# A change to a kernel

A Trainium2 kernel in raw Bass. Each change is traced through the code before it is run; then its result is given, and at the end why.

## The inputs

From the reference program:

~~~python
kernel_name = 'mk_adaln_d1_jaxref_r4_6be65d'
~~~

The reference program's inputs, by name, type and shape:

~~~text
L0_attn_x: float32 [2, 2048, 256]
L0_attn_Wq: float32 [256, 256]
L0_attn_Wk: float32 [256, 256]
L0_attn_Wv: float32 [256, 256]
L0_attn_Wo: float32 [256, 256]
L0_ffn_w1s: float32 [256, 1024]
L0_ffn_w2s: float32 [256, 1024]
L0_ffn_w3s: float32 [1024, 256]
L0_ffn_W1: float32 [8, 256, 1024]
L0_ffn_W2: float32 [8, 256, 1024]
L0_ffn_W3: float32 [8, 1024, 256]
L0_ffn_Wg: float32 [256, 8]
L0_c: float32 [2, 256]
L0_wmod: float32 [256, 1536]
~~~

## The kernel

This version passes the check below. Parts that the changes do not touch are left out, as marked.

~~~python
import concourse.bass as bass
from concourse import mybir
from contextlib import ExitStack
# ... lines 4 to 10 stand in the diff
ACT = mybir.ActivationFunctionType
AX = mybir.AxisListType
ds = bass.ds
P = 128
B, S, D = 2, 2048, 256
T = B * S
KD = D // P
H, HD = 16, 16
F = 1024
KF = F // P
E = 8
CHUNKS = T // P
TILE = 256
SUB = TILE // P
STEPS = T // TILE
TILES_MAX = T // TILE + E
# ... lines 27 to 34 stand in the diff
    def __init__(self, eng, sem, passed=0):
        self.eng, self.sem, self.passed, self.n = eng, sem, passed, 0
    def __call__(self, ins):
        ins.then_inc(self.sem, 1)
        self.n += 1
    def wait(self):
        self.eng.wait_ge(self.sem, self.passed + self.n)
    def step(self, ins):
        self(ins)
        self.wait()
class Tensors:
    def __init__(self, nc, stack):
        self.nc, self.stack = nc, stack
    def sb(self, name, shape, dtype=F32):
        return self.stack.enter_context(self.nc.sbuf_tensor(name, shape, dtype))
    def ps(self, name, shape):
        return self.stack.enter_context(self.nc.psum_tensor(name, shape, F32))
    def sem(self, name):
        return self.stack.enter_context(self.nc.semaphore(name))
# ... lines 54 to 60 left out
        last = nc.gpsimd.tensor_tensor(y, y, t, ALU.mult)
# ... lines 62 to 66 left out
def setup(nc, g, dram):
    with ExitStack() as stack:
        t = Tensors(nc, stack)
        cond = t.sb("cond", [P, KD, B])
        cond_e = t.sb("cond_e", [P, KD, B])
        cond_silu = t.sb("cond_silu", [P, KD, B])
# ... lines 73 to 79 stand in the diff
        row_ps = t.ps("row_ps", [P, 2, 512])
# ... lines 81 to 88 stand in the diff
                sp.dma_start(cond[:], dram["c"].rearrange("(k p) b -> p k b", p=P)).then_inc(cond_in, 16)
                sp.dma_start(wmod[:], dram["wmod"].rearrange("(k p) n -> p k n", p=P)).then_inc(wmod_in, 16)
                for i, w in enumerate(("wq", "wk", "wv")):
                    sp.dma_start(wqkv[:, :, i * D:(i + 1) * D],
                                 dram[w].rearrange("(k p) n -> p k n", p=P)).then_inc(wq_in, 16)
                sp.dma_start(g.wo[:], dram["wo"].rearrange("(k p) n -> p k n", p=P)).then_inc(wo_in, 16)
# ... lines 95 to 104 stand in the diff
                        n = min(10, SORTED // P - a)
# ... lines 106 to 112 stand in the diff
                nc.gpsimd.memset(zeros[:], 0.0).then_inc(zeroed, 1)
                order(nc.gpsimd.memset(g.ident[:], 0.0))
                order(nc.gpsimd.memset(g.mask[:], 0.0))
# ... lines 116 to 122 left out
                    pattern=[[-1, P]], channel_multiplier=1))
                order(nc.gpsimd.tensor_copy(g.identb[:], g.ident[:]))
# ... lines 125 to 135 stand in the diff
                                out=prev, in_=prev, compare_op=ALU.is_gt, fill=MASKED, base=0,
# ... lines 137 to 140 left out
                order.wait()
            @block.scalar
            def _(act):
                act.wait_ge(cond_in, 16)
                nc.scalar.activation(cond_e[:], cond[:], ACT.Exp, scale=-1.0).then_inc(act_done, 1)
                act.wait_ge(wq_in, 48)
                nc.scalar.activation(g.wqkv_hi[:, :, 0:D], wqkv[:, :, 0:D], ACT.Copy,
                                     scale=HD ** -0.5).then_inc(act_done, 1)
                nc.scalar.activation(g.wqkv_hi[:, :, D:3 * D], wqkv[:, :, D:3 * D], ACT.Copy).then_inc(act_done, 1)
            @block.vector
            def _(dve):
# ... lines 152 to 156 left out
                nc.vector.tensor_copy(
                    cond_wide[:], cond_silu[:].unsqueeze(3).broadcast_to([P, KD, B, P])).then_inc(silu_done, 1)
# ... lines 159 to 169 left out
                dve.wait_ge(row_used, B)
                order.wait()
# ... lines 172 to 178 left out
                order(nc.vector.scalar_tensor_tensor(
                    g.wqkv_lo[:, :, 0:D], wqkv[:, :, 0:D], HD ** -0.5, g.wqkv_hi[:, :, 0:D].bitcast(F32),
# ... lines 181 to 187 stand in the diff
                pe.wait_ge(silu_done, 1)
# ... lines 189 to 203 left out
def project(nc, g, dram):
    with ExitStack() as stack:
        t = Tensors(nc, stack)
        xn = t.sb("xn", [P, 2, SUB, D])
        h_t = t.sb("h_t", [P, 2, KD, TILE])
# ... lines 209 to 216 stand in the diff
        minus_half_var = t.sb("minus_half_var", [P, 2, SUB])
        guess = t.sb("guess", [P, 2, SUB], I32)
        rstd = t.sb("rstd", [P, 2, SUB])
        newt = t.sb("newt", [P, 2, SUB])
        h_ps = t.ps("h_ps", [P, KD, TILE])
        qk_ps = t.ps("qk_ps", [P, 2, 2, 512])
        v_ps = t.ps("v_ps", [P, 2, SUB, D])
        x_in = [t.sem(f"x_in{u}") for u in range(2)]
# ... lines 225 to 231 stand in the diff
            with eng.Fori(0, STEPS // 2 - 2) as k:
# ... lines 233 to 239 left out
        with nc.Block() as block:
            @block.sync
            def _(sp):
# ... lines 243 to 250 left out
                def body(n, u, k, last):
                    if inside(last, 4):
                        sp.wait_ge(x_in[u], 16 * (k + 2))
                        load(n + 4, u, k)
# ... lines 255 to 261 stand in the diff
                for u in range(2):
                    sp.wait_ge(qk_out[u], 16 * (STEPS // 2 + 1))
                    sp.wait_ge(v_out[u], 16 * (STEPS // 2 + 1))
# ... lines 265 to 277 stand in the diff
                    rsqrt(nc, order, rstd[:, u], guess[:, u], minus_half_var[:, u], newt[:, u],
# ... lines 279 to 282 left out
                    per = find_rstd(m, m % 2, m * per)
# ... lines 284 to 299 stand in the diff
                def evacuate_h(m, u, batch):
                    act.wait_ge(s["h_transposed"], m + 1)
                    for kd in range(KD):
# ... lines 303 to 305 left out
                        last_ins = nc.scalar.activation(h_hi[:, u, kd], h_ps[:, kd], ACT.Identity, bias=sh, scale=sc)
                    last_ins.then_inc(s["hi_ready"], 1)
                evacuate_h(0, 0, 0)
                def body(n, u, k, last):
                    if inside(last, 1):
                        evacuate_h(n + 1, 1 - u, (n + 1) // (STEPS // B))
                    act.wait_ge(s["qk_done"], n + 1)
                    act.wait_ge(qk_out[u], 16 * (k + 1))
                    for half in range(2):
                        last_ins = nc.scalar.activation(
                            qk[:, u, 0, 2 * half:2 * half + 2].rearrange("p m t -> p (m t)"),
                            qk_ps[:, u, half], ACT.Copy)
# ... lines 318 to 327 stand in the diff
                def take_stats(m, u, k, passed):
                    order = OwnOrder(dve, s["dve_own"], passed)
# ... lines 330 to 333 left out
                    order.wait()
# ... lines 335 to 337 left out
                    order.wait()
# ... lines 339 to 344 left out
                def normalise(m, u):
                    dve.wait_ge(s["rstd_ready"], m + 1)
                    for c in range(SUB):
                        last_ins = nc.vector.tensor_scalar(
                            xn[:, u, c], g.x[:, ds(m * SUB + c, 1), :].rearrange("p a d -> p (a d)"),
                            mean_var[:, u, c, 0:1], rstd[:, u, c:c + 1], ALU.subtract, ALU.mult)
                    last_ins.then_inc(s["xn_ready"], 1)
                def rest_of_h(m, u):
                    dve.wait_ge(s["hi_ready"], m + 1)
                    nc.vector.tensor_tensor(h_lo[:, u], h_t[:, u], h_hi[:, u].bitcast(F32),
                                            ALU.subtract).then_inc(s["lo_ready"], 1)
# ... lines 356 to 361 left out
                def body(n, u, k, last):
                    if inside(last, 1):
                        rest_of_h(n + 1, 1 - u)
                    if inside(last, 2):
                        dve.wait_ge(s["h_transposed"], n + 1)
# ... lines 367 to 369 left out
                    dve.wait_ge(s["qk_hi"], n + 1)
                    for half in range(2):
                        last_ins = nc.vector.tensor_tensor(
# ... lines 373 to 385 stand in the diff
                def transpose_h(m, u):
                    pe.wait_ge(s["xn_ready"], m + 1)
                    for kd in range(KD):
                        for c in range(SUB):
                            last_ins = nc.tensor.transpose(h_ps[:, kd, c * P:(c + 1) * P],
                                                           xn[:, u, c, kd * P:(kd + 1) * P], g.ident[:])
                    last_ins.then_inc(s["h_transposed"], 1)
                transpose_h(0, 0)
                def body(n, u, k, last):
# ... lines 395 to 397 left out
                    pe.wait_ge(s["qk_split"], n + 1)
                    for m in range(4):
# ... lines 400 to 406 stand in the diff
                                            [(h_hi[:, u, kd, cols], h_lo[:, u, kd, cols],
                                              g.wqkv_hi[:, kd, 2 * D:3 * D], g.wqkv_lo[:, kd, 2 * D:3 * D])
                                             for kd in range(KD)], None)
                    last_ins.then_inc(s["v_done"], 1)
# ... lines 411 to 416 left out
        last = nc.tensor.matmul(out, l_hi, r_hi, start=False, stop=(i == n - 1))
# ... lines 418 to 420 left out
def attend(nc, g, dram):
    with ExitStack() as stack:
# ... lines 423 to 436 stand in the diff
        mean_var = t.sb("mean_var2", [P, 2])
# ... lines 438 to 442 left out
        xn = t.sb("xn2", [P, D])
# ... lines 444 to 457 stand in the diff
        s = {n: t.sem("a_" + n) for n in names}
        LOADS = 9
        def chunks(eng, body, epilogue=None):
            body(0, 0, 0, True, False)
            body(1, 1, 0, False, False)
            with eng.Fori(1, CHUNKS // 2 - 1) as k:
                for u in range(2):
                    body(2 * k + u, u, k, False, False)
            body(CHUNKS - 2, 0, CHUNKS // 2 - 1, False, False)
            body(CHUNKS - 1, 1, CHUNKS // 2 - 1, False, True)
            if epilogue:
                epilogue(CHUNKS, 0)
        with nc.Block() as block:
            @block.sync
            def _(sp):
# ... lines 473 to 481 left out
                def store_h(c, u):
                    sp.wait_ge(s["h_ready"], c)
                    sp.dma_start(dram["h_rows"][ds(c * P - P, P), :], h[:, 1 - u, :]).then_inc(h_out[1 - u], 16)
                load(0, 0)
                load(1, 1)
                def body(c, u, k, first, last):
                    if not first:
                        store_h(c, u)
                    if not isinstance(c, int) or c + 2 < CHUNKS:
                        sp.wait_ge(s["pv_done"], 8 * c + 8 + 2)
                        load(c + 2, u)
                chunks(sp, body, store_h)
                for u in range(2):
# ... lines 495 to 502 stand in the diff
                OWN = 13
                def after(c, u):
                    order = OwnOrder(pool, s["pool_own"], (c - 1) * OWN)
# ... lines 506 to 512 left out
                    nc.gpsimd.tensor_tensor(
                        h[:, 1 - u], h_mul[:], g.shift_b[:, ds(batch, 1), :].rearrange("p a d -> p (a d)"),
                        ALU.add).then_inc(s["h_ready"], 1)
                    assert order.n == OWN
                chunks(pool, lambda c, u, k, first, last: None if first else after(c, u), after)
# ... lines 518 to 538 stand in the diff
                        n = 8 * c + p
                        if not (last and p == PAIRS - 1):
# ... lines 541 to 575 stand in the diff
                    x = g.x[:, ds(c - 1, 1), :].rearrange("p a d -> p (a d)")
# ... lines 577 to 584 stand in the diff
                    order.wait()
                    apart(nc, g)
                    order.step(nc.vector.bn_aggr(mean_var[:], stats[:]))
                    order(nc.vector.tensor_scalar(minus_half_var[:], mean_var[:, 1:2], EPS, -0.5, ALU.add, ALU.mult))
                    order.step(nc.vector.tensor_scalar(var[:], mean_var[:, 1:2], EPS, None, ALU.add))
                    nc.vector.tensor_scalar(guess[:], var[:].bitcast(I32), 1, -1, ALU.logical_shift_right,
                                            ALU.bitwise_xor).then_inc(s["guess_ready"], 1)
                def normalise(c):
                    dve.wait_ge(s["rstd_ready"], c)
                    x = g.x[:, ds(c - 1, 1), :].rearrange("p a d -> p (a d)")
                    nc.vector.tensor_scalar(xn[:], x, mean_var[:, 0:1], rstd[:, 0:1], ALU.subtract,
                                            ALU.mult).then_inc(s["xn_ready"], 1)
# ... lines 597 to 641 stand in the diff
                    last_ins.then_inc(s["scored"], 1)
                def transpose_probs(n, p):
                    pe.wait_ge(s["exp_done"], n + 1)
                    for i in range(2):
                        for w in range(2):
# ... lines 647 to 671 stand in the diff
                def project_att(c):
                    pe.wait_ge(s["att_t_ready"], c)
                    for kd in range(KD):
                        last_ins = nc.tensor.matmul(wo_ps[:, D:2 * D], att_t[:, kd], g.wo[:, kd],
                                                    start=(kd == 0), stop=(kd == KD - 1))
# ... lines 677 to 695 stand in the diff
                        n = 8 * c + p
                        if p == 1 and not first:
                            transpose_att(c)
                        if p == 3 and not first:
# ... lines 700 to 712 stand in the diff
                    transpose_att(c)
                    project_att(c)
                    transpose_h(c, u)
                    route_h(c)
                chunks(pe, body, epilogue)
def route(nc, g, dram):
    with ExitStack() as stack:
# ... lines 720 to 725 left out
        sums = t.sb("count_sums", [P, 2, CHUNKS, E])
# ... lines 727 to 732 left out
        raw_in, hi_done, lo_done, eight_ready, chosen, ranked, own = (
            t.sem("r_" + n) for n in ("raw_in", "hi_done", "lo_done", "eight_ready", "chosen", "ranked", "own"))
        with nc.Block() as block:
# ... lines 736 to 740 left out
            def _(act):
                for i in range(3):
                    act.wait_ge(raw_in, 48)
                    cols = slice(i * KD * F, (i + 1) * KD * F)
                    nc.scalar.activation(g.w_hi[:, 0, cols], g.raw[:, cols], ACT.Copy).then_inc(hi_done, 1)
            @block.gpsimd
            def _(pool):
# ... lines 748 to 750 left out
                for i in range(3):
                    pool.wait_ge(hi_done, i + 1)
                    cols = slice(i * KD * F, (i + 1) * KD * F)
                    nc.gpsimd.tensor_tensor(g.w_lo[:, 0, cols], g.raw[:, cols], g.w_hi[:, 0, cols].bitcast(F32),
                                            ALU.subtract).then_inc(lo_done, 1)
                pool.wait_ge(lo_done, 3)
# ... lines 757 to 806 left out
            def _(pe):
# ... lines 808 to 810 left out
                nc.tensor.matmul(count_ps[:, 0:CHUNKS * E], g.ones[:], flat, start=True, stop=True).then_inc(ranked, 1)
# ... lines 812 to 818 left out
def experts(nc, g, dram):
    with ExitStack() as stack:
# ... lines 821 to 832 left out
        h_ps = t.ps("e_h_ps", [P, KD, TILE])
# ... lines 834 to 837 left out
        s = {n: t.sem("e_" + n) for n in names}
        def tiles(eng, body, before=None):
# ... lines 840 to 843 left out
            def expert(e, slot, more):
                first = eng.value_load(g.bounds[0:1, ds(e, 1)], min_val=STEPS, max_val=STEPS + TILES_MAX - 1)
# ... lines 846 to 860 left out
        with nc.Block() as block:
            @block.sync
            def _(sp):
# ... lines 864 to 866 left out
                def body(i, slot, nxt, routed, last):
                    snap = (lambda v: v) if isinstance(i, int) else (lambda v: sp.snap(sp.to_reg(v)))
# ... lines 869 to 921 left out
            def _(act):
# ... lines 923 to 925 left out
                def body(i, slot, nxt, routed, last):
# ... lines 927 to 937 left out
                    if routed:
                        act.wait_ge(s["y_done"], i + 1)
                        act.wait_ge(s["y_out"], 16 * i)
                        nc.scalar.activation(y[:], y_ps[:, :, 0:D], ACT.Copy).then_inc(s["y_used"], 1)
# ... lines 942 to 944 left out
            def _(dve):
                def rest_of_h(i):
                    dve.wait_ge(s["h_hi_ready"], i + 1)
                    nc.vector.tensor_tensor(h_lo[:], h_ps[:], h_hi[:].bitcast(F32), ALU.subtract).then_inc(s["h_ready"], 1)
                def body(i, slot, nxt, routed, last):
                    def low(j):
                        dve.wait_ge(s["a_hi_done"], KF * i + j + 1)
                        nc.vector.tensor_tensor(a_lo[:, j], a[:, j % 3], a_hi[:, j].bitcast(F32),
                                                ALU.subtract).then_inc(s["a_ready"], 1)
# ... lines 954 to 963 left out
                    if not routed:
# ... lines 965 to 972 left out
                        nc.vector.tensor_tensor(x, x, gated[:], ALU.add).then_inc(s["gated_ready"], 1)
# ... lines 974 to 976 left out
            def _(pe):
                def transpose_h(i):
# ... lines 979 to 983 left out
                    ins.then_inc(s["h_transposed"], 1)
# ... lines 985 to 1012 left out
def combine(nc, g, dram):
    with ExitStack() as stack:
# ... lines 1015 to 1018 left out
        out = [t.sem(f"c_out{u}") for u in range(2)]
        fetched = [t.sem(f"c_fetched{u}") for u in range(2)]
        index_ready, used, ready, own = (t.sem("c_" + n) for n in ("index_ready", "used", "ready", "own"))
        with nc.Block() as block:
            @block.gpsimd
            def _(pool):
                pool.sem_inc(used, 2)
                with pool.Fori(0, CHUNKS // 2) as k:
                    for u in range(2):
# ... lines 1028 to 1030 left out
                        nc.gpsimd.tensor_copy(index[:, u], g.slots[:, ds(c, 1)]).then_inc(index_ready, 1)
# ... lines 1032 to 1038 left out
            def _(dve):
                with dve.Fori(0, CHUNKS // 2) as k:
                    for u in range(2):
# ... lines 1042 to 1044 left out
                        nc.vector.tensor_tensor(gated[:, u], routed[:, u],
                                                flat(g.gate_b[:, ds(c // (CHUNKS // B), 1), :]), ALU.mult).then_inc(used, 1)
                        dve.wait_ge(used, c + 3)
                        x = flat(g.x[:, ds(c, 1), :])
                        nc.vector.tensor_tensor(x, x, gated[:, u], ALU.add).then_inc(ready, 1)
            @block.sync
            def _(sp):
                with sp.Fori(0, CHUNKS // 2) as k:
                    for u in range(2):
                        c = 2 * k + u
                        sp.wait_ge(ready, c + 1)
                        sp.dma_start(dram["out"][ds(c * P, P), :],
                                     g.x[:, ds(c, 1), :].rearrange("p a d -> p (a d)")).then_inc(out[u], 16)
                for u in range(2):
                    sp.wait_ge(out[u], 16 * (CHUNKS // 2))
class Globals:
    def __init__(self, t):
        self.x = t.sb("x_res", [P, CHUNKS, D])
        self.ident = t.sb("ident", [P, P])
        self.before = t.sb("before", [P, P])
        self.ones = t.sb("ones", [P, P])
        self.magic = t.sb("magic", [P, SUB], I32)
        self.three_halves = t.sb("three_halves", [P, SUB])
        self.logits = t.sb("logits", [P, CHUNKS, E])
        self.scrap = t.sb("scrap", [P, 5])
# ... lines 1070 to 1077 stand in the diff
        self.wg = t.sb("wg_sb", [P, KD, E])
        self.shift_a = t.sb("shift_a", [P, B, KD])
# ... lines 1080 to 1083 left out
    def for_experts(self, t):
        self.slots = t.sb("slots", [P, CHUNKS], U32)
        self.bounds = t.sb("bounds", [P, E + 1], I32)
        self.w_hi = t.sb("w_hi", [P, 2, 3 * KD * F], F32R)
# ... lines 1088 to 1094 stand in the diff
    with ExitStack() as stack:
        g = Globals(Tensors(nc, stack))
# ... lines 1097 to 1129 left out
~~~

## The check

Each version is built for the chip and then run in the instruction-level simulator with its race detector on. The run must end, and the outputs must be finite and agree with the reference within bounds. A version can fail by a data race, a semaphore race, a deadlock, NaN or inf, wrong values, a read of memory that it has not written, or a refusal by the build. The simulator fills memory that was never written with NaN and refuses most reads of bytes that still belong to an earlier tile.

## Change 1, to the kernel above

~~~diff
--- before.py
+++ after.py
@@ -4,7 +4,6 @@
 F32 = mybir.dt.float32
 F32R = mybir.dt.float32r
 BF16 = mybir.dt.bfloat16
-F16 = mybir.dt.float16
 I32 = mybir.dt.int32
 U32 = mybir.dt.uint32
 ALU = mybir.AluOpType
@@ -27,8 +26,7 @@
 SORTED = (TILES_MAX + 1) * TILE
 EPS = 1e-5
 MASKED = -1e30
-VROW = 50
-VCOLS = 3 * HD + 1
+VROW = HD + 1
 PAIRS = H // 2
 RSQRT_MAGIC = 0x5F3759DF + 1
 class OwnOrder:
@@ -73,7 +71,7 @@
         cond_wide = t.sb("cond_wide", [P, KD, B, P])
         wmod = t.sb("wmod", [P, KD, 6 * D])
         wqkv = t.sb("wqkv", [P, KD, 3 * D])
-        zeros = t.sb("zeros", [P, 10, D])
+        zeros = g.zeros
         sign = t.sb("gate_sign", [P, B, D])
         size = t.sb("gate_size", [P, B, D])
         col_ps = t.ps("col_ps", [P, 512])
@@ -81,8 +79,9 @@
         cond_in, wmod_in, wq_in, wo_in = (t.sem(n) for n in ("cond_in", "wmod_in", "wq_in", "wo_in"))
         act_done, col_done, row_done, row_used = (
             t.sem(n) for n in ("s_act_done", "s_col_done", "s_row_done", "s_row_used"))
-        silu_done, dve_own, pool_own, zeroed, zero_out = (
-            t.sem(n) for n in ("silu_done", "s_dve_own", "s_pool_own", "zeroed", "zero_out"))
+        silu_done, dve_own, pool_own, zeroed = (
+            t.sem(n) for n in ("silu_done", "s_dve_own", "s_pool_own", "zeroed"))
+        pad_out, zero_out = g.pad_out, g.zero_out
         with nc.Block() as block:
             @block.sync
             def _(sp):
@@ -95,10 +94,9 @@
                 sp.dma_start(g.wg[:], dram["wg"].rearrange("(k p) n -> p k n", p=P)).then_inc(wo_in, 16)
                 sp.wait_ge(zeroed, 1)
                 sp.dma_start(dram["qk"].rearrange("a f t -> (a f) t")[:, 0:P].rearrange("(m p) t -> p m t", p=P),
-                             zeros[:, 0:4, :].rearrange("p a (c t) -> p (a c) t", t=P)).then_inc(zero_out, 16)
+                             zeros[:, 0:4, :].rearrange("p a (c t) -> p (a c) t", t=P)).then_inc(pad_out, 16)
                 sp.dma_start(dram["v"][0:P, :],
-                             zeros[:, 0:2, :].rearrange("p a b -> p (a b)")[:, 0:H * VROW // 2].bitcast(BF16)
-                             ).then_inc(zero_out, 16)
+                             zeros[:, 0:2, :].rearrange("p a b -> p (a b)")[:, 0:H * VROW]).then_inc(pad_out, 16)
                 for name in ("h_sorted", "y_sorted"):
                     rows = dram[name].rearrange("(a p) d -> p a d", p=P)
                     for a in range(0, SORTED // P, 10):
@@ -106,7 +104,7 @@
                         sp.dma_start(rows[:, a:a + n, :], zeros[:, 0:n, :]).then_inc(zero_out, 16)
                 sp.wait_ge(cond_in, 16)
                 sp.wait_ge(wo_in, 32)
-                sp.wait_ge(zero_out, 16 * (2 + 2 * -(-SORTED // P // 10)))
+                sp.wait_ge(pad_out, 32)
             @block.gpsimd
             def _(pool):
                 order = OwnOrder(pool, pool_own)
@@ -125,11 +123,11 @@
                 order(nc.gpsimd.affine_select(
                     out=g.before[:], in_=g.before[:], compare_op=ALU.is_gt, fill=0.0, base=0,
                     pattern=[[1, P]], channel_multiplier=-1))
-                for m in range(16):
+                for m in range(2):
                     for head in range(2):
                         prev = g.mask[:, m, head * 256:head * 256 + P]
                         own = g.mask[:, m, head * 256 + P:head * 256 + 2 * P]
-                        if m % (S // TILE) == 0:
+                        if m == 0:
                             order(nc.gpsimd.memset(prev, MASKED))
                         else:
                             order(nc.gpsimd.affine_select(
@@ -181,7 +179,6 @@
                     ALU.mult, ALU.subtract))
                 order(nc.vector.tensor_tensor(g.wqkv_lo[:, :, D:3 * D], wqkv[:, :, D:3 * D],
                                               g.wqkv_hi[:, :, D:3 * D].bitcast(F32), ALU.subtract))
-                order(nc.vector.memset(g.v_ones[:], 1.0))
                 order.wait()
             @block.tensor
             def _(pe):
@@ -209,8 +206,7 @@
         h_hi = t.sb("h_hi", [P, 2, KD, TILE], F32R)
         h_lo = t.sb("h_lo", [P, 2, KD, TILE], F32R)
         qk = t.sb("qk_hilo", [P, 2, 2, 4, TILE], F32R)
-        v_rows = t.sb("v_rows", [P, 2, SUB, H, VROW], BF16)
-        v_rest = t.sb("v_rest", [P, 2, SUB, D])
+        v_rows = t.sb("v_rows", [P, 2, SUB, H, VROW])
         stats = t.sb("stats", [P, 2, SUB, 6])
         mean_var = t.sb("mean_var", [P, 2, SUB, 2])
         var = t.sb("var", [P, 2, SUB])
@@ -225,7 +221,7 @@
         qk_out = [t.sem(f"qk_out{u}") for u in range(2)]
         v_out = [t.sem(f"v_out{u}") for u in range(2)]
         names = ("guess_ready", "rstd_ready", "xn_ready", "h_transposed", "hi_ready", "lo_ready",
-                 "qk_done", "v_done", "qk_hi", "v_0", "v_1", "qk_split", "v_rest_ready", "v_split", "dve_own",
+                 "qk_done", "v_done", "qk_hi", "qk_split", "v_ready", "ones_ready", "dve_own",
                  "pool_own")
         s = {n: t.sem("p_" + n) for n in names}
         def steps(eng, body):
@@ -255,7 +251,7 @@
                     sp.wait_ge(s["qk_split"], n + 3)
                     sp.dma_start(dram["qk"].rearrange("a (m p) t -> p (a m) t", p=P)[:, :, ds(n * TILE + P, TILE)],
                                  qk[:, u].rearrange("p a m t -> p (a m) t").bitcast(F32)).then_inc(qk_out[u], 16)
-                    sp.wait_ge(s["v_split"], n + 3)
+                    sp.wait_ge(s["v_ready"], n + 3)
                     sp.dma_start(dram["v"][ds(n * TILE + P, TILE), :].rearrange("(s p) c -> p s c", p=P),
                                  v_rows[:, u].rearrange("p s h c -> p s (h c)")).then_inc(v_out[u], 16)
                 steps(sp, body)
@@ -265,13 +261,12 @@
             @block.gpsimd
             def _(pool):
                 pool.sem_inc(s["qk_split"], 2)
-                pool.sem_inc(s["v_rest_ready"], 2)
-                pool.sem_inc(s["v_split"], 2)
+                pool.sem_inc(s["v_ready"], 2)
                 for u in range(2):
                     pool.sem_inc(qk_out[u], 16)
                     pool.sem_inc(v_out[u], 16)
                 for u in range(2):
-                    nc.gpsimd.tensor_copy(v_rows[:, u, :, :, 3 * HD:VROW], g.v_ones[:])
+                    nc.gpsimd.memset(v_rows[:, u, :, :, HD:VROW], 1.0).then_inc(s["ones_ready"], 1)
                 def find_rstd(m, u, passed):
                     order = OwnOrder(pool, s["pool_own"], passed)
                     pool.wait_ge(s["guess_ready"], m + 1)
@@ -284,16 +279,6 @@
                 def body(n, u, k, last):
                     if inside(last, 3):
                         find_rstd(n + 3, 1 - u, (n + 3) * per)
-                    pool.wait_ge(s["v_rest_ready"], n + 3)
-                    nc.gpsimd.tensor_tensor(g.scrap[:, 2:3], g.scrap[:, 1:2], g.scrap[:, 1:2], ALU.add)
-                    rest = v_rest[:, u].rearrange("p s (h d) -> p s h d", h=H)
-                    nc.gpsimd.tensor_copy(v_rows[:, u, :, :, HD:2 * HD], rest).then_inc(s["v_1"], 1)
-                    pool.wait_ge(s["v_1"], n + 1)
-                    for c in range(SUB):
-                        last_ins = nc.gpsimd.tensor_tensor(
-                            v_rows[:, u, c, :, 2 * HD:3 * HD], rest[:, c],
-                            v_rows[:, u, c, :, HD:2 * HD], ALU.subtract)
-                    last_ins.then_inc(s["v_split"], 1)
                 steps(pool, body)
             @block.scalar
             def _(act):
@@ -318,10 +303,8 @@
                     last_ins.then_inc(s["qk_hi"], 1)
                     act.wait_ge(s["v_done"], n + 1)
                     act.wait_ge(v_out[u], 16 * (k + 1))
-                    for c in range(SUB):
-                        last_ins = nc.scalar.activation(v_rows[:, u, c, :, 0:HD],
-                                                        v_ps[:, u, c].rearrange("p (h d) -> p h d", h=H), ACT.Copy)
-                    last_ins.then_inc(s["v_0"], 1)
+                    nc.scalar.activation(v_rows[:, u, :, :, 0:HD], v_ps[:, u].rearrange("p c (h d) -> p c h d", h=H),
+                                         ACT.Copy).then_inc(s["v_ready"], 1)
                 steps(act, body)
             @block.vector
             def _(dve):
@@ -373,13 +356,6 @@
                             qk[:, u, 1, 2 * half:2 * half + 2].rearrange("p m t -> p (m t)"), qk_ps[:, u, half],
                             qk[:, u, 0, 2 * half:2 * half + 2].rearrange("p m t -> p (m t)").bitcast(F32), ALU.subtract)
                     last_ins.then_inc(s["qk_split"], 1)
-                    dve.wait_ge(s["v_0"], n + 1)
-                    dve.wait_ge(s["v_split"], n + 1)
-                    for c in range(SUB):
-                        last_ins = nc.vector.tensor_tensor(
-                            v_rest[:, u, c].rearrange("p (h d) -> p h d", h=H),
-                            v_ps[:, u, c].rearrange("p (h d) -> p h d", h=H), v_rows[:, u, c, :, 0:HD], ALU.subtract)
-                    last_ins.then_inc(s["v_rest_ready"], 1)
                 steps(dve, body)
             @block.tensor
             def _(pe):
@@ -400,7 +376,7 @@
                         products(nc, qk_ps[:, u, m // 2, (m % 2) * TILE:(m % 2 + 1) * TILE],
                                  [(g.wqkv_hi[:, kd, m * P:(m + 1) * P], g.wqkv_lo[:, kd, m * P:(m + 1) * P],
                                    h_hi[:, u, kd], h_lo[:, u, kd]) for kd in range(KD)], s["qk_done"] if m == 3 else None)
-                    pe.wait_ge(s["v_rest_ready"], n + 1)
+                    pe.wait_ge(s["v_ready"], n + 1)
                     for c in range(SUB):
                         cols = slice(c * P, (c + 1) * P)
                         last_ins = products(nc, v_ps[:, u, c],
@@ -423,14 +399,12 @@
         t = Tensors(nc, stack)
         q_stack = t.sb("q_stack", [4 * HD, 2, H, P], F32R)
         k_stack = t.sb("k_stack", [4 * HD, 2, H, 2 * P], F32R)
-        v_win = t.sb("v_win", [P, 2, 2, H * VROW], BF16)
-        neg_max = t.sb("neg_max", [P, 2, 2])
+        v_win = t.sb("v_win", [P, 2, 2, H * VROW])
+        neg_max = t.sb("neg_max", [P, 4, 2])
         probs = t.sb("probs", [P, 2, 2, 2 * P])
-        pt_hi = t.sb("pt_hi", [P, 2, 4, P], F16)
-        pt_lo = t.sb("pt_lo", [P, 2, 4, P], F16)
-        sums = t.sb("inv_sums", [P, 2, PAIRS])
-        att_raw = t.sb("att_raw", [P, 2, PAIRS, HD])
-        att = t.sb("att", [P, 2, PAIRS, HD])
+        probs_t = t.sb("probs_t", [P, 2, 4, P])
+        sums = t.sb("inv_sums", [P, H])
+        att = t.sb("att", [P, H, HD])
         att_t = t.sb("att_t", [P, KD, P])
         gated = t.sb("gated", [P, D])
         stats = t.sb("stats2", [P, 6])
@@ -444,14 +418,13 @@
         h_mul = t.sb("h_mul", [P, D])
         h = t.sb("h2", [P, 2, D])
         h_t = t.sb("h2_t", [P, KD, P])
-        s_ps = t.ps("s_ps", [P, 2, 512])
+        s_ps = t.ps("s_ps", [P, 4, 512])
         pt_ps = t.ps("pt_ps", [P, 2, 512])
-        o_ps = t.ps("o_ps", [P, 2, 512])
+        o_ps = t.ps("o_ps", [P, 512])
         wo_ps = t.ps("wo_ps", [P, 512])
-        h_ps = t.ps("h2_ps", [P, 512])
         qkv_in = [t.sem(f"qkv_in{u}") for u in range(2)]
         h_out = [t.sem(f"h_out{u}") for u in range(2)]
-        names = ("scored", "max_ready", "exp_done", "p_transposed", "hi_done", "lo_done", "pv_done", "o_used",
+        names = ("scored", "max_ready", "exp_done", "p_transposed", "p_t_ready", "pv_done", "inverse_ready",
                  "att_ready", "att_transposed", "att_t_ready", "wo_done", "wo_used", "guess_ready",
                  "rstd_ready", "xn_ready", "h_ready", "h_transposed", "h_t_ready", "logits_done",
                  "logits_used", "dve_own", "pool_own")
@@ -495,8 +468,7 @@
                     sp.wait_ge(h_out[u], 16 * (CHUNKS // 2 + 1))
             @block.gpsimd
             def _(pool):
-                for name, n in (("p_transposed", 2), ("pv_done", 2), ("o_used", 2), ("att_transposed", 1),
-                                ("wo_used", 1), ("logits_used", 1)):
+                for name, n in (("p_transposed", 2), ("pv_done", 2), ("att_transposed", 1), ("logits_used", 1)):
                     pool.sem_inc(s[name], n)
                 for u in range(2):
                     pool.sem_inc(h_out[u], 16)
@@ -518,21 +490,12 @@
             @block.scalar
             def _(act):
                 def exps(n, p):
-                    r = p % 2
                     act.wait_ge(s["max_ready"], n + 1)
                     act.wait_ge(s["p_transposed"], n + 1)
                     for i in range(2):
-                        last_ins = nc.scalar.activation(probs[:, r, i], s_ps[:, r, i * 2 * P:(i + 1) * 2 * P],
-                                                        ACT.Exp, bias=neg_max[:, r, i:i + 1])
+                        last_ins = nc.scalar.activation(probs[:, p % 2, i], s_ps[:, p % 4, i * 2 * P:(i + 1) * 2 * P],
+                                                        ACT.Exp, bias=neg_max[:, p % 4, i:i + 1])
                     last_ins.then_inc(s["exp_done"], 1)
-                def att_evac(c):
-                    act.wait_ge(s["att_transposed"], c + 1)
-                    nc.scalar.activation(att_t[:].rearrange("p k t -> p (k t)"), wo_ps[:, 0:D],
-                                         ACT.Copy).then_inc(s["att_t_ready"], 1)
-                def h_evac(c):
-                    act.wait_ge(s["h_transposed"], c)
-                    nc.scalar.activation(h_t[:].rearrange("p k t -> p (k t)"), h_ps[:, 0:D],
-                                         ACT.Copy).then_inc(s["h_t_ready"], 1)
                 exps(0, 0)
                 def body(c, u, k, first, last):
                     for p in range(PAIRS):
@@ -541,35 +504,32 @@
                             exps(n + 1, p + 1)
                         act.wait_ge(s["p_transposed"], n + 3)
                         act.wait_ge(s["pv_done"], n + 1)
-                        nc.scalar.activation(pt_hi[:, p % 2].rearrange("p a t -> p (a t)"), pt_ps[:, p % 2],
-                                             ACT.Copy).then_inc(s["hi_done"], 1)
-                        if p == 1 and not first:
-                            att_evac(c)
-                        if p == 7 and not first:
-                            h_evac(c)
-                def epilogue(c, u):
-                    att_evac(c)
-                    h_evac(c)
-                chunks(act, body, epilogue)
+                        nc.scalar.activation(probs_t[:, p % 2].rearrange("p a t -> p (a t)"), pt_ps[:, p % 2],
+                                             ACT.Copy).then_inc(s["p_t_ready"], 1)
+                chunks(act, body)
             @block.vector
             def _(dve):
                 def row_max(n, p):
                     dve.wait_ge(s["scored"], n + 1)
-                    nc.vector.tensor_reduce(neg_max[:, p % 2, :], s_ps[:, p % 2].rearrange("p (i t) -> p i t", i=2),
+                    nc.vector.tensor_reduce(neg_max[:, p % 4, :], s_ps[:, p % 4].rearrange("p (i t) -> p i t", i=2),
                                             AX.X, ALU.max, negate=True).then_inc(s["max_ready"], 1)
-                def evacuate_o(c, half, order):
-                    dve.wait_ge(s["pv_done"], 8 * c + 4 * half + 4 + 2)
-                    o = o_ps[:, half, 0:PAIRS * VROW].rearrange("p (h c) -> p h c", h=PAIRS)
-                    order(nc.vector.tensor_reduce(
-                        att_raw[:, half], o[:, :, 0:3 * HD].rearrange("p h (a d) -> p h d a", a=3), AX.X, ALU.add))
-                    nc.vector.reciprocal(sums[:, half], o[:, :, 3 * HD]).then_inc(s["o_used"], 1)
-                    order.wait()
-                    dve.wait_ge(s["o_used"], 2 * c + half + 3)
-                    if half == 0:
-                        dve.wait_ge(s["att_transposed"], c + 1)
+                def evacuate_o(c):
+                    dve.wait_ge(s["pv_done"], 8 * c + 2)
+                    o = o_ps[:, 0:H * VROW].rearrange("p (h c) -> p h c", h=H)
+                    nc.vector.reciprocal(sums[:], o[:, :, HD]).then_inc(s["inverse_ready"], 1)
+                    dve.wait_ge(s["att_transposed"], c)
+                    dve.wait_ge(s["inverse_ready"], c)
                     nc.vector.tensor_tensor(
-                        att[:, half], att_raw[:, half], sums[:, half].unsqueeze(2).broadcast_to([P, PAIRS, HD]),
+                        att[:], o[:, :, 0:HD], sums[:].unsqueeze(2).broadcast_to([P, H, HD]),
                         ALU.mult).then_inc(s["att_ready"], 1)
+                def att_evac(c):
+                    dve.wait_ge(s["att_transposed"], c + 1)
+                    nc.vector.tensor_copy(att_t[:].rearrange("p k t -> p (k t)"), wo_ps[:, 0:D]
+                                          ).then_inc(s["att_t_ready"], 1)
+                def h_evac(c):
+                    dve.wait_ge(s["h_transposed"], c)
+                    nc.vector.tensor_copy(h_t[:].rearrange("p k t -> p (k t)"), wo_ps[:, 0:D]
+                                          ).then_inc(s["h_t_ready"], 1)
                 def residual(c, order):
                     dve.wait_ge(s["wo_done"], c)
                     batch = (c - 1) // (CHUNKS // B)
@@ -577,8 +537,10 @@
                     nc.vector.tensor_tensor(gated[:], wo_ps[:, D:2 * D],
                                             g.gate_a[:, ds(batch, 1), :].rearrange("p a d -> p (a d)"),
                                             ALU.mult).then_inc(s["wo_used"], 1)
-                    dve.wait_ge(s["wo_used"], c + 1)
+                    dve.wait_ge(s["wo_used"], c)
                     order(nc.vector.tensor_tensor(x, x, gated[:], ALU.add))
+                def statistics(c, order):
+                    x = g.x[:, ds(c - 1, 1), :].rearrange("p a d -> p (a d)")
                     order.wait()
                     apart(nc, g)
                     order(nc.vector.bn_stats(stats[:], x))
@@ -597,45 +559,53 @@
                 def keep_logits(c):
                     dve.wait_ge(s["logits_done"], c)
                     nc.vector.tensor_copy(g.logits[:, ds(c - 1, 1), :].rearrange("p a e -> p (a e)"),
-                                          h_ps[:, D:D + E]).then_inc(s["logits_used"], 1)
-                row_max(0, 0)
-                row_max(1, 1)
-                EVAC, RES = 1, 5
+                                          wo_ps[:, D:D + E]).then_inc(s["logits_used"], 1)
+                for p in range(3):
+                    row_max(p, p)
+                RES = 5
                 def body(c, u, k, first, last):
+                    order = OwnOrder(dve, s["dve_own"], RES * (c - 1))
                     for p in range(PAIRS):
                         n = 8 * c + p
-                        dve.wait_ge(s["hi_done"], n + 1)
-                        nc.vector.tensor_tensor(pt_lo[:, p % 2].rearrange("p a t -> p (a t)"), pt_ps[:, p % 2],
-                                                pt_hi[:, p % 2].rearrange("p a t -> p (a t)"),
-                                                ALU.subtract).then_inc(s["lo_done"], 1)
-                        if not (last and p >= PAIRS - 2):
-                            row_max(n + 2, p)
                         if p == 0 and not first:
-                            evacuate_o(c - 1, 1, OwnOrder(dve, s["dve_own"], (2 * EVAC + RES) * (c - 1) + EVAC))
+                            evacuate_o(c)
+                        if not (last and p >= PAIRS - 3):
+                            row_max(n + 3, (p + 3) % PAIRS)
+                        if p == 1 and not first:
+                            att_evac(c)
                         if p == 3 and not first:
-                            residual(c, OwnOrder(dve, s["dve_own"], (2 * EVAC + RES) * (c - 1) + 2 * EVAC))
-                        if p == 4:
-                            evacuate_o(c, 0, OwnOrder(dve, s["dve_own"], (2 * EVAC + RES) * c))
+                            residual(c, order)
+                        if p == 4 and not first:
+                            statistics(c, order)
                         if p == 5 and not first:
                             normalise(c)
                         if p == 7 and not first:
+                            h_evac(c)
                             keep_logits(c)
                 def epilogue(c, u):
-                    evacuate_o(c - 1, 1, OwnOrder(dve, s["dve_own"], (2 * EVAC + RES) * (c - 1) + EVAC))
-                    residual(c, OwnOrder(dve, s["dve_own"], (2 * EVAC + RES) * (c - 1) + 2 * EVAC))
+                    order = OwnOrder(dve, s["dve_own"], RES * (c - 1))
+                    evacuate_o(c)
+                    att_evac(c)
+                    residual(c, order)
+                    statistics(c, order)
                     normalise(c)
+                    h_evac(c)
                     keep_logits(c)
                 chunks(dve, body, epilogue)
             @block.tensor
             def _(pe):
                 def scores(n, p, u, k, guard=True):
-                    r = p % 2
+                    r = p % 4
+                    PER_BATCH = CHUNKS // B // 2
                     if p == 0:
                         pe.wait_ge(qkv_in[u], 16 * LOADS * (k + 1))
                     if guard:
-                        pe.wait_ge(s["exp_done"], n - 1)
-                    mask = g.mask[:, ds(k, 1), :].rearrange("p a t -> p (a t)") if u == 0 else g.mask[:, 1, :]
-                    nc.tensor.matmul(s_ps[:, r], g.identb[:], mask, start=True, stop=False)
+                        pe.wait_ge(s["exp_done"], n - 3)
+                    which = 1 if u else (k + PER_BATCH - 1) // PER_BATCH - k // PER_BATCH
+                    if not isinstance(which, int):
+                        which = pe.snap(pe.to_reg(which), min_val=0, max_val=1)
+                    nc.tensor.matmul(s_ps[:, r], g.identb[:], g.mask[:, ds(which, 1), :].rearrange("p a t -> p (a t)"),
+                                     start=True, stop=False)
                     for i in range(2):
                         last_ins = nc.tensor.matmul(s_ps[:, r, i * 2 * P:(i + 1) * 2 * P], q_stack[:, u, 2 * p + i],
                                                     k_stack[:, u, 2 * p + i], start=False, stop=(i == 1))
@@ -647,25 +617,22 @@
                             last_ins = nc.tensor.transpose(pt_ps[:, p % 2, (2 * i + w) * P:(2 * i + w + 1) * P],
                                                            probs[:, p % 2, i, w * P:(w + 1) * P], g.ident[:])
                     last_ins.then_inc(s["p_transposed"], 1)
-                def weigh(c, n, p, u):
-                    pe.wait_ge(s["lo_done"], n + 1)
-                    half = p // 4
-                    if p % 4 == 0:
-                        pe.wait_ge(s["o_used"], 2 * c + half + 1)
+                def weigh(c, n, p, u, first):
+                    pe.wait_ge(s["p_t_ready"], n + 1)
+                    if p == 0 and not first:
+                        pe.wait_ge(s["att_ready"], c)
                     for i in range(2):
                         head = 2 * p + i
-                        col = (head % PAIRS) * VROW
+                        col = head * VROW
                         for w in range(2):
-                            for part, pt in enumerate((pt_lo, pt_hi)):
-                                last_ins = nc.tensor.matmul(
-                                    o_ps[:, half, col:col + VCOLS], pt[:, p % 2, 2 * i + w],
-                                    v_win[:, u, w, head * VROW:head * VROW + VCOLS],
-                                    start=(w == 0 and part == 0), stop=(w == 1 and part == 1))
+                            last_ins = nc.tensor.matmul(
+                                o_ps[:, col:col + VROW], probs_t[:, p % 2, 2 * i + w],
+                                v_win[:, u, w, head * VROW:(head + 1) * VROW], start=(w == 0), stop=(w == 1))
                     last_ins.then_inc(s["pv_done"], 1)
                 def transpose_att(c):
-                    pe.wait_ge(s["att_ready"], 2 * c)
-                    pe.wait_ge(s["wo_used"], c)
-                    a = att[:].rearrange("p a h d -> p (a h d)")
+                    pe.wait_ge(s["att_ready"], c)
+                    pe.wait_ge(s["logits_used"], c)
+                    a = att[:].rearrange("p h d -> p (h d)")
                     for kd in range(KD):
                         last_ins = nc.tensor.transpose(wo_ps[:, kd * P:(kd + 1) * P], a[:, kd * P:(kd + 1) * P], g.ident[:])
                     last_ins.then_inc(s["att_transposed"], 1)
@@ -677,19 +644,19 @@
                     last_ins.then_inc(s["wo_done"], 1)
                 def transpose_h(c, u):
                     pe.wait_ge(s["h_ready"], c)
-                    pe.wait_ge(s["logits_used"], c)
                     for kd in range(KD):
-                        last_ins = nc.tensor.transpose(h_ps[:, kd * P:(kd + 1) * P], h[:, 1 - u, kd * P:(kd + 1) * P],
+                        last_ins = nc.tensor.transpose(wo_ps[:, kd * P:(kd + 1) * P], h[:, 1 - u, kd * P:(kd + 1) * P],
                                                        g.ident[:])
                     last_ins.then_inc(s["h_transposed"], 1)
                 def route_h(c):
                     pe.wait_ge(s["h_t_ready"], c)
                     for kd in range(KD):
-                        last_ins = nc.tensor.matmul(h_ps[:, D:D + E], h_t[:, kd], g.wg[:, kd],
+                        last_ins = nc.tensor.matmul(wo_ps[:, D:D + E], h_t[:, kd], g.wg[:, kd],
                                                     start=(kd == 0), stop=(kd == KD - 1))
                     last_ins.then_inc(s["logits_done"], 1)
                 scores(0, 0, 0, 0, guard=False)
                 scores(1, 1, 0, 0, guard=False)
+                scores(2, 2, 0, 0, guard=False)
                 transpose_probs(0, 0)
                 def body(c, u, k, first, last):
                     for p in range(PAIRS):
@@ -700,13 +667,14 @@
                             project_att(c)
                         if p == 7 and not first:
                             transpose_h(c, u)
-                        if p < PAIRS - 2:
-                            scores(n + 2, p + 2, u, k)
+                        guard = not (first and p == 0)
+                        if p < PAIRS - 3:
+                            scores(n + 3, p + 3, u, k, guard)
                         elif not last:
-                            scores(n + 2, p + 2 - PAIRS, 1 - u, k + u)
+                            scores(n + 3, p + 3 - PAIRS, 1 - u, k + u)
                         if not (last and p == PAIRS - 1):
                             transpose_probs(n + 1, (p + 1) % PAIRS)
-                        weigh(c, n, p, u)
+                        weigh(c, n, p, u, first)
                         if p == 7 and not first:
                             route_h(c)
                 def epilogue(c, u):
@@ -1070,8 +1038,9 @@
         self.gate_b = t.sb("gate_b", [P, B, D])
     def for_attention(self, t):
         self.identb = t.sb("identb", [P, P], BF16)
-        self.mask = t.sb("mask", [P, 16, 512], BF16)
-        self.v_ones = t.sb("v_ones", [P, SUB, H, 2], BF16)
+        self.mask = t.sb("mask", [P, 2, 512], BF16)
+        self.zeros = t.sb("zeros", [P, 10, D])
+        self.pad_out, self.zero_out = t.sem("pad_out"), t.sem("zero_out")
         self.wqkv_hi = t.sb("wqkv_hi", [P, KD, 3 * D], F32R)
         self.wqkv_lo = t.sb("wqkv_lo", [P, KD, 3 * D], F32R)
         self.wo = t.sb("wo_sb", [P, KD, D])
@@ -1088,7 +1057,7 @@
         self.w_lo = t.sb("w_lo", [P, 2, 3 * KD * F], F32R)
         self.raw = t.sb("w_raw", [P, 3 * KD * F])
 def adaln_block(nc, dram, stages=9):
-    for name, shape, dtype in (("qk", [2, 2 * D, T + P], F32), ("v", [T + P, H * VROW], BF16),
+    for name, shape, dtype in (("qk", [2, 2 * D, T + P], F32), ("v", [T + P, H * VROW], F32),
                                ("h_rows", [T, D], F32), ("h_sorted", [SORTED, D], F32),
                                ("y_sorted", [SORTED, D], F32)):
         dram[name] = nc.dram_tensor(name + "_scratch", shape, dtype, kind="Internal").ap()
~~~

### Trace

1. The diff, hunk by hunk.
- Constants: `F16` goes; `VROW = HD + 1` = 17; `VCOLS` goes.
- Setup: `zeros = g.zeros`; `pad_out, zero_out = g.pad_out, g.zero_out`. Two pad DMAs count on `pad_out`, the `h_sorted`/`y_sorted` fills on `zero_out`; the final wait becomes `sp.wait_ge(pad_out, 32)`.
- Mask: 16 rows become 2; the `v_ones` memset goes.
- Project: fp32 `v_rows`, no `v_rest`; semaphores `v_ready` and `ones_ready`; Pool and DVE splitting removed; one ACT evacuation.
- Attend buffers: fp32 `v_win`, four-deep `neg_max` and `s_ps`, `probs_t`, one `o_ps` bank, and `wo_ps` absorbs `h_ps`.
- Attend engines: ACT copies to `probs_t`; DVE takes `att_evac` and `h_evac`; scores run three ahead with a computed mask index; `weigh` uses one fp32 product.
- Globals: `mask` [P, 2, 512], `zeros`, two semaphores. DRAM `v` becomes F32.

2. Does space hold? In attention globals `mask` falls from 16384 to 2048 bytes, `v_ones` leaves, and `zeros` adds 10240: a net fall. `v_rows` and `v_win` each go from 6400 to 4352 bytes; `probs_t` is 4096, as the two fp16 tiles were together. PSUM in attend is 4 + 2 + 1 + 1 = 8 banks. Space closes.

3. Is the pad fill of `v` well shaped? `zeros[:, 0:2, :]` flattens to 512 columns and `[:, 0:H * VROW]` takes 272, the DRAM row width, in the same dtype. `sp.wait_ge(pad_out, 32)` covers both pad DMAs.

4. Project, `v_ready`. Pool seeds 2. For n=0 PE waits 1, ACT increments to 3, and SP waits `n + 3` = 3. For n=2 PE waits 3, meaning evacuation 0 is finished, so `v_ps[:, 0]` is free. ACT's `act.wait_ge(v_out[u], 16 * (k + 1))` needs k earlier stores beyond the seed. Each `v_ps[:, u]` is 2 x 256 fp32, one bank, so the single ACT read stays in a bank that PE has left. The last trip, n=15, waits 18 and gets 2 + 16. This count closes.

5. Nothing waits for `ones_ready`. Can the store read the seventeenth column early? The memsets precede Pool's `find_rstd` calls. ACT's evacuation depends on `xn_ready`, which depends on Pool's `rstd_ready`. The Trainium skill (GPSIMD Engine Reference) has each core finish its share of one instruction before starting the next, and completion takes all eight cores; the `rstd` write therefore follows the memsets on every core.

6. Attend, score slots. Score n uses slot n%4, last used by n-4, and waits `exp_done >= n - 3`, so exp n-4 is done. At n=3 the guard is off because the slot is fresh; n=4 waits 1. DVE primes maxima 0 to 2 and then takes n+3; at the last chunk both PE and DVE stop after p=4. `neg_max` has the same depth: max n follows score n and therefore exp n-4.

7. Mask index. `PER_BATCH` is 8. For u=0, `(k + 7) // 8 - k // 8` gives 0 at k=0 and k=8, and 1 at k=1, 7, 9 and 15. Row 0 masks the previous window at each batch start, as `m % 8 == 0` did. The bounds 0 and 1 fit the two rows. The Trainium skill does not say how the register division lowers.

8. Probability slots. exp n waits `p_transposed >= n + 1` with seed 2, so transpose n-2 is done. The copy into `probs_t` waits `pv_done >= n + 1`, so product n-2 is done. `transpose_probs(n+1)` overwrites slot (n+1)%2 after PE waited `p_t_ready >= n` in `weigh(n-1)`. All three close.

9. `o_ps`. For c=1 DVE waits `pv_done >= 10`, eight products plus the seed, then reads 272 columns. PE's next chunk waits `att_ready >= c` before its first `start=True` write, so neither a bank collision nor overwriting arises. Each head's two matmuls are consecutive, so no other group's bit clear intervenes.

10. `wo_ps`. PE transposes `att`, DVE copies, `project_att` waits `att_t_ready`, DVE reads D:2D, and `transpose_h` waits `h_ready`, which follows that read through the residual and statistics. `route_h` waits `h_t_ready`; the next `transpose_att` waits `logits_used >= c`, seed 1. The shared bank is handed over each time. Could the order block? At p=0 DVE's evacuation needs products already issued in the preceding body, and PE's `transpose_probs(8c+1)` needs the maximum taken at the preceding p=6. No cycle appears.

11. Own counts: residual contributes 1; statistics contributes `bn_stats`, `bn_aggr`, `minus_half_var` and `var`, making 5 = `RES`. `wo_used` loses its seed, and the wait falls from c+1 to c.

12. Who waits for `zero_out` now? `SORTED // P` is 25 * 256 / 128 = 50, so each of the two tensors takes five DMAs: ten fills, 160 counts. The removed line waited `16 * (2 + 2 * 5)` = 192, including them all. Its replacement covers only the two pads. No added line waits on `zero_out`, and unchanged lines that ran before could not have waited on `g.zero_out`, which the diff newly creates.

13. Does other work order those ten fills? SP's later DMAs share its queue, but the skill page on DMA states that only the completion semaphore orders dependent DMAs, and that completion is not FIFO per issuing engine. Engine waits or a stage end do not count the fills' completion. The fills read `g.zeros` and write all of `h_sorted` and `y_sorted`. Later stages write routed rows into those same tensors; the exact scatter lines are left out, but the names and the expert stage's `y_out` show the use. No printed wait on `zero_out` orders fill against routed write, and a zero that landed late would erase a routed row.

14. A second exposure: `zeros` and `zero_out` belong to `for_attention`, whose space appears to give way to `for_experts` buffers such as `w_hi` and `raw`. No wait on `zero_out` holds those writes back from a fill still reading `zeros`. Releasing the semaphore is a related, weaker concern; the freeing lines are left out.

15. Weighing: the attention pipeline's counts, banks and masks hold. The missing completion wait for the ten fills stands on every schedule as an absent order, though the data will usually have landed. The forecast is that the race detector reports a data race on the sorted scratch tensors or on the reused `zeros` bytes. A semaphore report is the main alternative; an unseen draining step in the stage change is the main route to a pass.

Verdict before the run: it fails with a data race (chance of passing: 13 in 100).

### Result

The version passed the check.

## Why change 1 passed

A near version failed with a data race:

~~~text
PsumBankConflict: PSUM bank conflict (core 0): DVE READ(o_ps) and the earlier PE WRITE(o_ps) both use PSUM bank 6, partitions 0-31, and nothing orders them: the earlier instruction is PE instruction #724 and engine DVE is only synchronized with PE instructions through #716.
Prior Instruction I-2546 :  PE Matmult out=[dt.float32@o_ps_set+153:[[512, 128], [1, 17]]] in=[dt.float32@v_win_set+425:[[1088, 128], [1, 17]], dt.float32@probs_t_set+384:[[1024, 128], [1, 128]]] start_tensor_calc=False stop_tensor_calc=True tile_size=(128, 128) tile_position=(0, 0)  update:S[a_pv_done]++1
[cut]
~~~

From that version to this one (the hunks that bear on the fault; 8 others are left out):

~~~diff
--- before.py
+++ after.py
@@ -469,6 +469,5 @@
             @block.gpsimd
             def _(pool):
-                for name, n in (("p_transposed", 2), ("pv_done", 2), ("att_ready", 2), ("att_transposed", 1),
-                                ("wo_used", 1), ("logits_used", 1)):
+                for name, n in (("p_transposed", 2), ("pv_done", 2), ("att_transposed", 1), ("logits_used", 1)):
                     pool.sem_inc(s[name], n)
                 for u in range(2):
@@ -515,13 +514,12 @@
                     nc.vector.tensor_reduce(neg_max[:, p % 4, :], s_ps[:, p % 4].rearrange("p (i t) -> p i t", i=2),
                                             AX.X, ALU.max, negate=True).then_inc(s["max_ready"], 1)
-                def evacuate_o(c, half):
-                    dve.wait_ge(s["pv_done"], 8 * c + 4 * half + 4 + 2)
-                    o = o_ps[:, half * PAIRS * VROW:(half + 1) * PAIRS * VROW].rearrange("p (h c) -> p h c", h=PAIRS)
-                    nc.vector.reciprocal(sums[:, half], o[:, :, HD]).then_inc(s["inverse_ready"], 1)
-                    if half == 0:
-                        dve.wait_ge(s["att_transposed"], c + 1)
-                    dve.wait_ge(s["inverse_ready"], 2 * c + half + 1)
+                def evacuate_o(c):
+                    dve.wait_ge(s["pv_done"], 8 * c + 2)
+                    o = o_ps[:, 0:H * VROW].rearrange("p (h c) -> p h c", h=H)
+                    nc.vector.reciprocal(sums[:], o[:, :, HD]).then_inc(s["inverse_ready"], 1)
+                    dve.wait_ge(s["att_transposed"], c)
+                    dve.wait_ge(s["inverse_ready"], c)
                     nc.vector.tensor_tensor(
-                        att[:, half], o[:, :, 0:HD], sums[:, half].unsqueeze(2).broadcast_to([P, PAIRS, HD]),
+                        att[:], o[:, :, 0:HD], sums[:].unsqueeze(2).broadcast_to([P, H, HD]),
                         ALU.mult).then_inc(s["att_ready"], 1)
                 def att_evac(c):
@@ -570,8 +568,8 @@
                     for p in range(PAIRS):
                         n = 8 * c + p
+                        if p == 0 and not first:
+                            evacuate_o(c)
                         if not (last and p >= PAIRS - 3):
                             row_max(n + 3, (p + 3) % PAIRS)
-                        if p == 0 and not first:
-                            evacuate_o(c - 1, 1)
                         if p == 1 and not first:
                             att_evac(c)
@@ -580,6 +578,4 @@
                         if p == 4 and not first:
                             statistics(c, order)
-                        if p == 4:
-                            evacuate_o(c, 0)
                         if p == 5 and not first:
                             normalise(c)
@@ -622,9 +618,8 @@
                                                            probs[:, p % 2, i, w * P:(w + 1) * P], g.ident[:])
                     last_ins.then_inc(s["p_transposed"], 1)
-                def weigh(c, n, p, u):
+                def weigh(c, n, p, u, first):
                     pe.wait_ge(s["p_t_ready"], n + 1)
-                    half = p // 4
-                    if p % 4 == 0:
-                        pe.wait_ge(s["att_ready"], 2 * c + half - 1 + 2)
+                    if p == 0 and not first:
+                        pe.wait_ge(s["att_ready"], c)
                     for i in range(2):
                         head = 2 * p + i
~~~

The riskiest place is `o_ps`, now one bank: DVE must not read it while PE writes any head. The printed handshake spans the whole chunk. DVE's `dve.wait_ge(s["pv_done"], 8 * c + 2)` needs all eight products of each finished chunk above the seed of 2 (10 at c=1). PE's `if p == 0 and not first: pe.wait_ge(s["att_ready"], c)` holds the next chunk's first product until DVE's last read of `o_ps`, the multiply, has completed.

The near version split the bank into halves by address. At `if p == 4: evacuate_o(c, 0)`, DVE waited only for `8 * c + 4 * half + 4 + 2`, which is 6 at c=0: products p=0 to 3. PE's second half waited `2 * c + half - 1 + 2`, which is 2, already met by the seed `("att_ready", 2)`. The message's write at `o_ps_set+153` is column 9 x 17, head 9, hence p=4, and updates `a_pv_done`; c=0 is likely. DVE read the first half with PE #724 unordered, synchronized only through #716.

The deciding rule, in the message and on the PSUM page, is that two engines conflict on a bank and quadrant even at different columns. On a chip the near version's overlap could raise a collision and corrupt data (not run).

The trace in hindsight. Step 13 went wrong, and step 15 built the forecast on it. "Engine waits or a stage end do not count the fills' completion" assumed how a stage end is treated; nothing printed or cited shows that. Step 12's count is right: ten fills, 160 counts, and no wait on `zero_out` is printed. But neither supposed second access was established: step 13 said the scatter lines were unseen, and step 14 the freeing lines. A missing wait is not yet an unordered pair, so "on every schedule" was too strong.

The printed code did offer a bounded test: `o_ps` and `wo_ps` under the bank rule. Steps 9 and 10 made it and closed it with the right waits, so the forecast should have rested there.

The passing version still lacks the removed `zero_out` wait. The run reported no race from it, and why is not shown. The DMA page's rule that sharing a queue is no substitute for waiting on a completion semaphore still stands, and chip safety of the fills is not settled here. Recounting finds no wrong number in the other steps.

To carry over. When PSUM tiles are packed into one bank, check that reader and writer hand over the whole bank, and recount the seeded waits at the first chunk. Treat a removed DMA wait as a data race only once both accesses and the lack of order between them are established.
